# A change to a kernel

A Trainium2 kernel in raw Bass. Each change is traced through the code before it is run; then its result is given, and at the end why.

## The inputs

From the reference program:

~~~python
kernel_name = 'mk_adaln_ffn_d1_seqx_r2_9d275b'
~~~

The reference program's inputs, by name, type and shape:

~~~text
x: float32 [16, 512, 512]
fside_16xSxS_0: float32 [16, 512, 512]
cond_64: float32 [16, 64]
mask_BxS_bk0: bool [16, 512]
L0_cond_g_in: float32 [512]
L0_cond_null_attn_bias: float32 [16]
L0_cond_Wq: float32 [512, 1024]
L0_cond_Wkv: float32 [512, 128]
L0_cond_Wo: float32 [1024, 512]
L0_cond_g_out: float32 [512]
L0_ffn_norm_weight: float32 [512]
L0_ffn_router_weight: float32 [16, 512]
L0_ffn_router_bias: float32 [16]
L0_ffn_fc1_weight: float32 [16, 2048, 512]
L0_ffn_fc1_bias: float32 [16, 2048]
L0_ffn_fc2_weight: float32 [16, 512, 2048]
L0_ffn_fc2_bias: float32 [16, 512]
~~~

## The kernel

This version passes the check below. Parts that the changes do not touch are left out, as marked.

~~~python
from contextlib import ExitStack
import concourse.bass as bass
import concourse.mybir as mybir
from concourse.alu_op_type import AluOpType as ALU
F32 = mybir.dt.float32
F32R = mybir.dt.float32r
BF16 = mybir.dt.bfloat16
# ... lines 8 to 13 stand in the diff
B, S, D = 16, 512, 512
H, DH = 16, 64
E, F = 16, 2048
N = B * S
NT = N // P
QT = S // P
KD = D // P
KO = H * DH // P
CAP = N // E
CT = CAP // P
# ... lines 24 to 29 left out
NONE = NT
KCOLS = 8
DEPTH = 7
# ... lines 33 to 35 left out
ATTEND_SIGNALS = {
# ... lines 37 to 41 left out
    "q_ready": 2, "q_kept": 2, "q_turned": 2, "qT_hi_done": 2, "qT_done": 2, "null_ready": 1, "null_summed": 1,
    "max_begun": 1, "hide_ready": 1, "bias_ready": 4, "scored": 4, "biased": 4, "tile_max": 4, "max_found": 1,
    "max_ready": 1, "max_kept": 1, "alpha_ready": 1, "probs_ready": 4, "pT_turned": 4, "pT_hi_done": 4,
    "pT_done": 4, "sum_kept": 1, "sum_ready": 1, "inv_ready": 1, "weight_ready": 1, "weight_turned": 1,
# ... lines 46 to 52 stand in the diff
        self.eng, self.sem, self.base, self.n = eng, sem, base, 0
    def inc(self, instruction):
        instruction.then_inc(self.sem, 1)
        self.n += 1
    def wait(self):
        self.eng.wait_ge(self.sem, self.base + self.n)
    def step(self, instruction):
        self.inc(instruction)
        self.wait()
def f32(ap):
    return ap.bitcast(F32)
def spread(ap, shape):
    return ap.unsqueeze(len(ap.shape)).to_broadcast(shape)
def alone(eng, passed):
    eng.sem_inc(passed, 1)
def make_lists(nc, ctx, io, keep):
    with ExitStack() as scope:
        def sb(name, shape, dt=F32):
            return scope.enter_context(nc.sbuf_tensor("lists_" + name, shape, dt))
        def sem(name):
            return ctx.enter_context(nc.semaphore("lists_" + name))
# ... lines 74 to 76 left out
        seen = sb("seen", [P, NT])
        seen_pair = sb("seen_pair", [P, NT, QT])
        tri = sb("tri", [P, QT, QT])
        zero = sb("zero", [P, NT * QT])
# ... lines 81 to 102 left out
        with nc.Block() as block:
            @block.sync
            def _(sp):
                sp.dma_start(mask8[:, :], io["mask"].to_broadcast([P, N])).then_inc(mask_in, 16)
# ... lines 107 to 109 left out
                sp.dma_start(keep["null_k"][:, :], io["null_k"].to_broadcast([P, DH])).then_inc(const_in, 16)
                for name in ("g_out", "norm_w"):
                    sp.dma_start(keep[name][:, :], io[name].to_broadcast([P, D])).then_inc(const_in, 16)
                sp.dma_start(keep["null_bias"][:, :], io["null_bias"].to_broadcast([P, H])).then_inc(const_in, 16)
                sp.dma_start(keep["router_b"][:, :], io["router_b"].to_broadcast([P, E])).then_inc(const_in, 16)
# ... lines 115 to 124 left out
            def _(pool):
# ... lines 126 to 140 left out
                pool.affine_select(out=ident[:, :], in_=ident[:, :], compare_op=ALU.not_equal, fill=1.0,
                                   base=0, pattern=[[-1, P]], channel_multiplier=1).then_inc(ident_done, 1)
# ... lines 143 to 147 left out
            def _(act):
                act.wait_ge(mask_in, 16)
                nc.scalar.activation(keep["hidden"][:, 0:NT, :], mask8[:, :].rearrange("p (t j) -> p t j", j=P),
                                     ACT.Copy, bias=MASKED, scale=-MASKED).then_inc(hidden_done, 1)
                act.wait_ge(gain_in, 16)
                for n, (raw, hi, _) in enumerate(splits):
                    act.wait_ge(raw_in[n], 16)
                    for k in range(KD):
                        last = nc.scalar.activation(hi[:, k, :], raw[:, k, :], ACT.Copy, scale=g_col[:, k:k + 1])
                    last.then_inc(hi_done, 1)
                act.wait_ge(hidden_done, 1)
            @block.vector
            def _(dve):
# ... lines 161 to 166 left out
                seen4 = seen[:, :].rearrange("p (b q) -> p b q", q=QT)
                has4 = has[:, :].rearrange("p (b q) -> p b q", q=QT)
                dve.wait_ge(mask_in, 16)
                words = mask8[:, :].bitcast(I32).rearrange("p (t j) -> p t j", j=P // 4)
                step.step(nc.vector.tensor_reduce(has[:, :], words, AX_X, ALU.max))
                step.step(nc.vector.tensor_scalar(has[:, :], has[:, :], 0.0, None, ALU.is_gt))
                step.step(nc.vector.tensor_copy(seen4[:, :, 0], has4[:, :, 0]))
                for q in range(1, QT):
                    step.step(nc.vector.tensor_tensor(seen4[:, :, q], seen4[:, :, q - 1], has4[:, :, q], ALU.max))
                pair5 = seen_pair[:, :, :].rearrange("p (b q) k -> p b q k", q=QT)
                for q in range(QT):
# ... lines 178 to 184 stand in the diff
                step.step(nc.vector.tensor_tensor(begin[:, :], ranks[:, :, QT - 1], begin[:, :], ALU.subtract))
                step.step(nc.vector.tensor_tensor(carry[:, :].rearrange("p (t k) -> p t k", k=QT), ranks,
                                                  spread(begin[:, :], [P, NT, QT]), ALU.subtract))
                step.inc(nc.vector.tensor_scalar(carry[:, :], carry[:, :], 1.0, None, ALU.is_gt))
                dve.wait_ge(iotas_done, 4)
                dve.wait_ge(slots_done, 1)
                step.inc(nc.vector.tensor_scalar(diag[:, :], off_diag[:, :], 0.0, None, ALU.is_equal))
                for a in range(2):
                    step.step(nc.vector.scalar_tensor_tensor(hit_k[:, a, :], rank_k[:, :], slot[:, a:a + 1], pairs,
                                                             ALU.is_equal, ALU.mult))
# ... lines 195 to 215 left out
                step.wait()
# ... lines 217 to 221 left out
def attend(nc, ctx, io, keep):
    with ExitStack() as scope:
        def sb(name, shape, dt=F32):
            return scope.enter_context(nc.sbuf_tensor("attend_" + name, shape, dt))
        signals = keep["signals"]
        counted = [s for group in signals.values() for s in group]
        def sem(name):
            return signals[name][0]
# ... lines 230 to 244 left out
        bias = sb("bias", [P, H, P])
# ... lines 246 to 251 left out
        sums, total, kept_sum = sb("sums", [P, H]), sb("total", [P, 2, H]), sb("kept_sum", [P, H])
# ... lines 253 to 266 left out
        bank = [scope.enter_context(nc.psum_tensor(f"attend_bank{n}", [P, 512], F32)) for n in range(8)]
# ... lines 268 to 299 left out
            sems(n, 2) for n in ("pv_ready", "pv_scaled", "old_scaled", "o_ready", "oT_hi_done", "oT_done"))
        proj_ready, y_ready, y_squared, y_rooted, y_root = (
            sem(n) for n in ("proj_ready", "y_ready", "y_squared", "y_rooted", "y_root"))
# ... lines 303 to 308 stand in the diff
        wo_raw = spread_w[:, :, :, :].rearrange("p w g q -> p (w g q)").rearrange("p (k d) -> p k d", d=D)
        def half_wo(a):
            return slice(a * KO // 2, (a + 1) * KO // 2)
# ... lines 312 to 315 left out
        def turns(eng, body):
# ... lines 317 to 319 left out
            with eng.Fori(0, full) as i:
# ... lines 321 to 323 left out
        def done(eng, signal, n):
            eng.wait_ge(signal, n + 2)
        def free(eng, signal, n):
            eng.wait_ge(signal, n + 1)
        with nc.Block() as block:
            @block.sync
            def _(sp):
# ... lines 331 to 350 left out
                def load_wo(a):
                    if a == 1:
                        sp.wait_ge(wo_done, 2)
                    sp.dma_start(wo_raw, io["wo"][:, half_wo(a), :]).then_inc(wo_in, 16)
                def weights_in(n):
                    if isinstance(n, int) and n == 0:
                        sp.wait_ge(wo_done, 3)
# ... lines 358 to 372 left out
                def fill(j):
                    tiles = slice(j * NT // DEPTH, (j + 1) * NT // DEPTH)
# ... lines 375 to 412 left out
                def shift(n, out, mean, r, ready, signal):
                    done(pool, ready, n)
                    alone(pool, passed)
                    nc.gpsimd.tensor_scalar(out, mean, r, -1.0, ALU.mult, ALU.mult).then_inc(signal, 1)
# ... lines 417 to 636 left out
            def _(dve):
# ... lines 638 to 671 left out
                def begin_max(n):
# ... lines 673 to 677 left out
                    nc.vector.scalar_tensor_tensor(neg_max[:, 0, :], null_dot[:, :], -SCALE, keep["null_bias"][:, :],
                                                   ALU.mult, ALU.add).then_inc(max_begun, 1)
                def add_bias(n, c):
# ... lines 681 to 684 left out
                    nc.vector.scalar_tensor_tensor(flat(sc[:, g, :]), b_s[c][:, :], SCALE, flat(bias[:, g, :]),
                                                   ALU.mult, ALU.add).then_inc(biased[c], 1)
                def highest(n, c):
                    g = slice(c * GH, (c + 1) * GH)
                    done(dve, biased[c], n)
                    free(dve, max_found, n)
                    nc.vector.tensor_reduce(neg_tile[:, g], sc[:, g, :], AX_X, ALU.max, negate=True)\
                        .then_inc(tile_max[c], 1)
                def raise_max(n):
# ... lines 694 to 703 left out
                    nc.vector.tensor_tensor(drop[:, :], neg_new[:, :], old, ALU.subtract).then_inc(max_ready, 1)
# ... lines 705 to 709 left out
                def new_sums(n):
# ... lines 711 to 720 left out
                    nc.vector.tensor_tensor(total[:, 1, :], kept_sum[:, :], sums[:, :], ALU.add).then_inc(sum_ready, 1)
# ... lines 722 to 726 left out
                    nc.vector.tensor_tensor(new[:, 0, :, :], kept_sum[:, :].rearrange("p (g t) -> p g t", t=2),
                                            new[:, 1, :, :], ALU.mult).then_inc(weight_ready, 1)
                def scale_new(n, b):
# ... lines 730 to 732 left out
                    nc.vector.tensor_tensor(flat(spread_w[:, 1, g, :]), b_pv[b][:, :], flat(spread_w[:, 1, g, :]),
                                            ALU.mult).then_inc(pv_scaled[b], 1)
# ... lines 735 to 737 left out
                def out_rows(n):
# ... lines 739 to 741 left out
                    nc.vector.scalar_tensor_tensor(xn[:, :], y[:, :], y_r[:, :], keep["norm_w"][:, :],
                                                   ALU.mult, ALU.mult).then_inc(xn_ready, 1)
                def keep_logits(n):
# ... lines 745 to 747 left out
                    nc.vector.tensor_tensor(flat(keep["logits"][:, bass.ds(at, 1), :]), b_lg[:, 0:E],
                                            keep["router_b"][:, :], ALU.add).then_inc(logits_kept, 1)
                nc.vector.memset(state[:, 1, :, :], 0.0).then_inc(begun, 1)
                nc.vector.memset(total[:, 0, :], 1.0).then_inc(begun, 1)
                nc.vector.memset(total[:, 1, :], 1.0).then_inc(begun, 1)
# ... lines 753 to 758 left out
                nc.vector.tensor_copy(flat(state[:, 0, :, :]), null_col[:, :].to_broadcast([P, KO * P])).then_inc(begun, 1)
                dve.wait_ge(begun, 1 + CONSTANTS)
                def split_wo(a):
# ... lines 762 to 767 stand in the diff
                    if on(-2):
                        begin_max(j - 2)
                    if on(0):
# ... lines 771 to 821 left out
                    if on(-1):
                        query_parts(j - 1, 0)
                    if on(-5):
# ... lines 825 to 830 stand in the diff
                def turned(n, out, source, parts, ready, signal):
                    done(pe, ready, n)
                    for k in range(parts):
                        last = nc.tensor.transpose(out[:, k * P:(k + 1) * P], source(k), ident[:, :])
                    last.then_inc(signal, 1)
                def key_rows(n):
                    turned(n, b_kx, lambda k: k_n[:, k * P:(k + 1) * P], KD, k_normed, kx_turned)
                def query_rows(n):
                    turned(n, b_qx, lambda k: q_n[:, k * P:(k + 1) * P], KD, q_normed, qx_turned)
                def keys_values(n):
                    done(pe, kx_done, n)
                    for k in range(KD):
                        last = matmul3(nc, b_kv[:, 0:3 * DH], (kx_hi[:, k, :], kx_lo[:, k, :]),
                                       (keep["wkv_hi"][:, k, :], keep["wkv_lo"][:, k, :]), k == 0, k == KD - 1)
                    last.then_inc(kv_ready, 1)
                def keys_turned(n):
                    turned(n, b_kT, lambda k: kkv[:, 0:P], 1, kv_kept, k_turned)
                def queries(n, a):
                    done(pe, qx_done, n)
                    cols = slice(a * 512, (a + 1) * 512)
                    for k in range(KD):
                        last = matmul3(nc, b_q[a][:, :], (qx_hi[:, k, :], qx_lo[:, k, :]),
                                       (keep["wq_hi"][:, k, cols], keep["wq_lo"][:, k, cols]), k == 0, k == KD - 1)
                    last.then_inc(q_ready[a], 1)
# ... lines 855 to 857 left out
                def scores(n, c):
                    done(pe, kT_done, n)
                    done(pe, qT_done[c // 2], n)
                    for m in range(GH // 2):
                        g = c * GH // 2 + m
                        last = matmul3(nc, b_s[c][:, 2 * m * P:2 * (m + 1) * P], (qT_hi[:, g, :], qT_lo[:, g, :]),
                                       (flat(kT_hi[:, :, :]), flat(kT_lo[:, :, :])), True, True)
                    last.then_inc(scored[c], 1)
                def probs_turned(n, c):
                    turned(n, b_pT[c], lambda k: sc[:, c * GH + k, :], GH, probs_ready[c], pT_turned[c])
                def products(n, b):
# ... lines 869 to 871 left out
                    for t in range(2):
                        place = slice(DH - t * DH, 3 * DH - t * DH)
                        heads = slice(8 * b + t, 8 * b + 8, 2)
                        last = matmul3(nc, b_pv[b][:, :], (v_hi[:, place], v_lo[:, place]),
                                       (pT_hi[:, heads, :], pT_lo[:, heads, :]), t == 0, t == 1)
                    last.then_inc(pv_ready[b], 1)
# ... lines 878 to 881 left out
                def project(n):
                    if isinstance(n, int) and n == 0:
                        pe.wait_ge(wo_done, 3)
                    done(pe, oT_done[0], n)
                    done(pe, oT_done[1], n)
                    for k in range(KO):
                        last = matmul3(nc, b_o[:, :], (oT_hi[:, k, :], oT_lo[:, k, :]),
                                       (keep["wo_hi"][:, k, :], keep["wo_lo"][:, k, :]), k == 0, k == KO - 1)
                    last.then_inc(proj_ready, 1)
                def rows_turned(n):
                    turned(n, b_xnT, lambda k: xn[:, k * P:(k + 1) * P], KD, xn_ready, xn_turned)
                def logits(n):
                    done(pe, xnT_copied, n)
                    for k in range(KD):
                        last = nc.tensor.matmul(b_lg[:, 0:E], xnT[:, k, :], keep["router_wT"][:, k, :],
                                                start=(k == 0), stop=(k == KD - 1))
                    last.then_inc(logit_ready, 1)
                pe.wait_ge(begun, 1 + CONSTANTS)
                def turn(j, on, upto, edge):
# ... lines 901 to 996 left out
                    if on(-2):
                        if edge:
                            pe.wait_ge(pT_done[2], upto(-3))
                        pe.wait_ge(logits_kept, upto(-7))
# ... lines 1001 to 1033 left out
        with nc.Block() as block:
# ... lines 1035 to 1039 left out
            def _(pool):
                for s in counted[1::4]:
                    pool.sem_clear(s)
            @block.scalar
            def _(act):
                for s in counted[2::4]:
                    act.sem_clear(s)
            @block.vector
            def _(dve):
                for s in counted[3::4]:
                    dve.sem_clear(s)
def route(nc, ctx, io, keep):
# ... lines 1052 to 1086 stand in the diff
        tile_id = sb("tile_id_r", [P, NT])
        part_id = sb("part_id_r", [P, 1])
        source = sb("source", [P, NT])
# ... lines 1090 to 1112 stand in the diff
                pool.iota(same_i[:, :], [[1, P]], base=P, channel_multiplier=-1).then_inc(same_int, 1)
                pool.iota(tile_id[:, :], [[1, NT]], base=0, channel_multiplier=0,
                          allow_small_or_imprecise_dtypes=True).then_inc(iota_ready, 1)
                pool.iota(part_id[:, :], [[1, 1]], base=0, channel_multiplier=1,
                          allow_small_or_imprecise_dtypes=True).then_inc(iota_ready, 1)
                pool.iota(keep["ids_a"][:, :], [[1, 16]], base=0, channel_multiplier=0,
                          allow_small_or_imprecise_dtypes=True).then_inc(iota_ready, 1)
                pool.iota(keep["ids_b"][:, :], [[1, 32]], base=0, channel_multiplier=0,
                          allow_small_or_imprecise_dtypes=True).then_inc(iota_ready, 1)
# ... lines 1122 to 1250 stand in the diff
                step.inc(nc.vector.tensor_copy(keep["pos_a"][:, :, :], pos_p[:, :, :]))
                step.step(nc.vector.tensor_scalar(pos_i[:, :, :], pos_i[:, :, :], 31, None, ALU.bitwise_and))
                step.inc(nc.vector.tensor_copy(keep["pos_b"][:, :, :], pos_i[:, :, :]))
                step.inc(nc.vector.tensor_copy(keep["tile_ids"][:, :], tile_id[:, :]))
                step.inc(nc.vector.tensor_copy(keep["part_id"][:, :], part_id[:, :]))
                step.wait()
            @block.sync
            def _(sp):
# ... lines 1259 to 1261 left out
                sp.dma_start(keep["meta_dram"].rearrange("(t p) c -> p t c", p=P), meta[:, :, :]).then_inc(meta_out, 16)
                sp.wait_ge(meta_out, 16)
def experts(nc, ctx, io, keep):
    HALF = CAP // 2
# ... lines 1266 to 1270 left out
    with ExitStack() as scope:
        def sb(name, shape, dt=F32):
            return scope.enter_context(nc.sbuf_tensor("experts_" + name, shape, dt))
        def sem(name):
            return ctx.enter_context(nc.semaphore("experts_" + name))
        def bank(name):
            return scope.enter_context(nc.psum_tensor("experts_" + name, [P, 512], F32))
# ... lines 1278 to 1308 left out
        rows = sb("rows", [P, CT, D])
# ... lines 1310 to 1325 left out
        meta_in, rows_in, rows_id_ready, next_ready = sem("meta_in"), sem("rows_in"), sem("rows_id_ready"), sem("next_ready")
# ... lines 1327 to 1332 left out
        with nc.Block() as block:
# ... lines 1334 to 1700 left out
            def _(pe):
# ... lines 1702 to 1715 left out
                def product(target, slot, w, side, x, first, last_in):
                    for k in range(2):
# ... lines 1718 to 1721 left out
                        for i, (left, right) in enumerate(((left_hi, right_hi), (left_hi, right_lo), (left_lo, right_hi))):
                            last = nc.tensor.matmul(target[:, 0:HALF], left, right, start=first and k == 0 and i == 0,
                                                    stop=last_in and k == 1 and i == 2, skip_group_check=True)
                    last.then_inc(product_done, 1)
                def fc2(e, q, f, c):
# ... lines 1727 to 1729 left out
                    cols = slice(c * P, (c + 1) * P)
                    last = matmul3(nc, b_y[c][:, :], (h_hi[:, slot, f, cols], h_lo[:, slot, f, cols]),
# ... lines 1732 to 1799 left out
                with pe.Fori(0, E - 1) as e:
                    side = pe.snap(e % 2)
                    for q in range(1, Q):
                        after_c0, after_p4, turned = None, None, None
                        if q in (4, 5):
                            after_c0 = lambda: turn_next(e + 1, (q - 4) * 2, e * Q + q)
                            if q == 5:
                                turned = lambda: pe.wait_ge(t_ready, (e + 1) * 8 + 1)
                            after_p4 = lambda: turn_next(e + 1, (q - 4) * 2 + 1, e * Q + q)
                        elif q == 6:
                            after_c0 = lambda: list_after(e + 2)
                            turned = lambda: pe.wait_ge(t_ready, (e + 1) * 8 + 5)
# ... lines 1812 to 1820 left out
def program(nc, io):
    ctx = ExitStack()
    with ctx:
        def sb(name, shape, dt=F32):
            return ctx.enter_context(nc.sbuf_tensor(name, shape, dt))
# ... lines 1826 to 1832 stand in the diff
            "meta_dram": nc.dram_tensor("meta_dram", [N, META], F32).ap(),
            "weight_dram": nc.dram_tensor("weight_dram", [4 * KO, P], F32).ap(),
            "kl_dram": nc.dram_tensor("kl_dram", [NPAIR, KCOLS], I32).ap(),
        }
        with ExitStack() as scope:
            def sa(name, shape, dt=F32):
                return scope.enter_context(nc.sbuf_tensor(name, shape, dt))
# ... lines 1840 to 1852 left out
            keep["signals"] = {name: [scope.enter_context(nc.semaphore(f"attend_{name}{k}")) for k in range(n)]
# ... lines 1854 to 1904 left out
~~~

## The check

Each version is built for the chip and then run in the instruction-level simulator with its race detector on. The run must end, and the outputs must be finite and agree with the reference within bounds. A version can fail by a data race, a semaphore race, a deadlock, NaN or inf, wrong values, a read of memory that it has not written, or a refusal by the build. The simulator fills memory that was never written with NaN and refuses most reads of bytes that still belong to an earlier tile. The race detector takes semaphore waits and drains, with what follows from them, as order. Queue order serves between TensorE's matmuls and transposes, except in the row-tile case below; on another engine it does not order a compute instruction's write after an earlier compute instruction's read, whatever the distance. It also counts as data races, when nothing orders them, two engines on one PSUM bank and 32-partition quadrant, reads included; two matmuls from different row tiles of one tiling mode into one bank and quadrant; and two Pool instructions in which different Q7 cores both read or both write the same 16 partitions, the cores being counted from each operand's start partition. A wait on an engine's compute instruction covers its earlier compute instructions. Most reads of SBUF or PSUM bytes last written under another tensor's name are refused, padding included.

## Change 1, to the kernel above

~~~diff
--- before.py
+++ after.py
@@ -8,6 +8,8 @@
 I32 = mybir.dt.int32
 U32 = mybir.dt.uint32
 U8 = mybir.dt.uint8
+I16 = mybir.dt.int16
+U16 = mybir.dt.uint16
 ACT = mybir.ActivationFunctionType
 AX_X = mybir.AxisListType.X
 P = 128
@@ -46,7 +48,7 @@
     "weight_copied": 1, "pv_ready": 2, "pv_scaled": 2, "old_scaled": 2, "o_ready": 2, "oT_hi_done": 2,
     "oT_done": 2, "proj_ready": 1, "y_ready": 1, "y_squared": 1, "y_rooted": 1, "y_root": 1, "xn_ready": 1,
     "xn_turned": 1, "xnT_copied": 1, "logit_ready": 1, "logits_kept": 1, "null_in": 1, "begun": 1, "passed": 1,
-    "wo_in": 1, "wo_hi_done": 1, "wo_done": 1,
+    "wo_in": 1, "wo_hi_done": 1, "wo_done": 1, "elsewhere": 1,
 }
 class Count:
     def __init__(self, eng, sem, base=0):
@@ -178,7 +180,7 @@
                     step.step(nc.vector.tensor_tensor(pair5[:, :, q, :], has4,
                                                       tri[:, q, :].unsqueeze(1).to_broadcast([P, B, QT]), ALU.mult))
                 pairs = seen_pair[:, :, :].rearrange("p t k -> p (t k)")
-                step.inc(nc.vector.tensor_copy(keep["seen"][:, :], seen[:, :]))
+                step.inc(nc.vector.tensor_scalar(keep["unseen"][:, :], seen[:, :], -1.0, 1.0, ALU.mult, ALU.add))
                 step.step(nc.vector.tensor_tensor_scan(rank_k[:, :], pairs, zero[:, :], 0.0, ALU.add, ALU.add))
                 ranks = rank_k[:, :].rearrange("p (t k) -> p t k", k=QT)
                 step.step(nc.vector.tensor_reduce(begin[:, :], seen_pair[:, :, :], AX_X, ALU.add))
@@ -303,6 +305,7 @@
         xn_ready, xn_turned, xnT_copied, logit_ready, logits_kept = (
             sem(n) for n in ("xn_ready", "xn_turned", "xnT_copied", "logit_ready", "logits_kept"))
         wo_in, wo_hi_done, wo_done = sem("wo_in"), sem("wo_hi_done"), sem("wo_done")
+        elsewhere = sem("elsewhere")
         null_in, begun, passed = sem("null_in"), sem("begun"), sem("passed")
         CONSTANTS = 9
         ident, half = keep["ident"], keep["half"]
@@ -762,6 +765,15 @@
                     dve.wait_ge(wo_hi_done, a + 2)
                     nc.vector.tensor_tensor(keep["wo_lo"][:, half_wo(a), :], wo_raw, f32(keep["wo_hi"][:, half_wo(a), :]),
                                             ALU.subtract).then_inc(wo_done, 1)
+                def logits_elsewhere(n):
+                    done(dve, logits_kept, n)
+                    spare = bias[:, 0:NT * E // P, :].rearrange("p h j -> p (h j)").rearrange("p (t e) -> p t e", e=E)
+                    nc.vector.tensor_tensor(spare, keep["logits"][:, NONE, :].unsqueeze(1).to_broadcast([P, NT, E]),
+                                            spread(keep["unseen"][:, :], [P, NT, E]), ALU.mult).then_inc(elsewhere, 1)
+                    dve.wait_ge(elsewhere, 2)
+                    nc.vector.tensor_tensor(keep["logits"][:, 0:NT, :], keep["logits"][:, 0:NT, :], spare, ALU.add)\
+                        .then_inc(elsewhere, 1)
+                    dve.wait_ge(elsewhere, 3)
                 def turn(j, on, upto, edge):
                     if edge and on(0) and 0 < j < 3:
                         split_wo(j - 1)
@@ -825,6 +837,8 @@
                         out_stats(j - 5)
                     if on(-7):
                         keep_logits(j - 7)
+                    if edge and not on(-3) and on(-4):
+                        logits_elsewhere(j - 7)
                 turns(dve, turn)
             @block.tensor
             def _(pe):
@@ -1052,35 +1066,55 @@
     J = NT // (P // E)
     L = P // E
     W = J * P
+    HW = W // 2
+    ROUNDS = 16
+    HALVES = ROUNDS // 2
+    CUT = 384
+    UNIT = 2.0 ** -16
     with ExitStack() as scope:
+        scope.enter_context(nc.allow_low_precision(reason="counts are whole numbers up to 1024"))
         def sb(name, shape, dt=F32):
             return scope.enter_context(nc.sbuf_tensor("route_" + name, shape, dt))
         def sem(name):
             return ctx.enter_context(nc.semaphore("route_" + name))
         def bank(name):
             return scope.enter_context(nc.psum_tensor("route_" + name, [P, 512], F32))
-        lg = sb("lg", [P, J, L, E])
-        gate = sb("gate", [P, J, L, E])
-        stand_in = sb("stand_in", [P, J, L, E])
-        unseen = sb("unseen", [P, NT])
+        gate = sb("gate", [P, NT, E])
         row_max = sb("row_max", [P, NT])
         row_sum = sb("row_sum", [P, NT])
+        none_sum = sb("none_sum", [P, NT])
+        lg = sb("lg", [P, J, L, E])
         val = sb("val", [P, W])
-        flag = sb("flag", [P, W])
+        mirror = sb("mirror", [P, W], I32)
+        key = sb("key", [P, W], I32)
+        low = sb("low", [P, W])
+        rest = sb("rest", [P, W])
+        reached_d = sb("reached_d", [P, W + CUT], BF16)
+        reached_a = sb("reached_a", [P, W + W - CUT], BF16)
+        count_d = sb("count_d", [P, 4], F32R)
+        count_a = sb("count_a", [P, 4], F32R)
+        none4 = sb("none4", [P, 4])
+        ladder = sb("ladder", [P, 4])
+        bound = sb("bound", [P, 4])
+        limit = [sb("limit_hi", [P, 4]), sb("limit_lo", [P, 4])]
+        next_limit = sb("next_limit", [P, 4])
+        met = sb("met", [P, 4])
+        steps = sb("steps", [P, 1])
+        base = sb("base", [P, 1])
+        found = [sb("found_hi", [P, 1]), sb("found_lo", [P, 1])]
         greater = sb("greater", [P, W])
         equal = sb("equal", [P, W])
-        rank = sb("rank", [P, W])
+        rank_g = sb("rank_g", [P, W])
+        rank_e = sb("rank_e", [P, W])
+        place_e = sb("place_e", [P, W])
+        flag = sb("flag", [P, W])
         zero = sb("zero", [P, W])
-        count = sb("count", [P, 1])
-        cand = sb("cand", [P, 1], I32)
-        undo = sb("undo", [P, 1], I32)
-        bit_f = sb("bit_f", [P, 1])
-        bit_i = sb("bit_i", [P, 1], I32)
-        need = sb("need", [P, 1])
+        share = sb("share", [P, 1])
         same_i = sb("same_i", [P, P], I32)
         same = sb("same", [P, P])
+        same_r = sb("same_r", [P, P], F32R)
+        same_h = sb("same_h", [P, P], F32R)
         before = sb("before", [P, P])
-        taken = sb("taken", [P, J, L, E])
         pos_f = sb("pos_f", [P, EP, NT])
         pos_i = sb("pos_i", [P, EP, NT], I32)
         pos_p = sb("pos_p", [P, EP, NT], I32)
@@ -1090,23 +1124,29 @@
         meta = sb("meta", [P, NT, META])
         b_val = [bank("b_val0"), bank("b_val1")]
         b_pos = [bank("b_pos0"), bank("b_pos1")]
-        b_cnt, b_gt, b_eq, b_sel = bank("b_cnt"), bank("b_gt"), bank("b_eq"), bank("b_sel")
-        lg_ready, val_turned, val_ready = sem("lg_ready"), sem("val_turned"), sem("val_ready")
+        b_met, b_gt, b_eq = bank("b_met"), bank("b_gt"), bank("b_eq")
+        lg_ready = sem("lg_ready")
+        val_turned, val_ready, key_ready, low_ready = sem("val_turned"), sem("val_ready"), sem("key_ready"), sem("low_ready")
         iota_ready, same_int, same_ready, before_ready = (
             sem("iota_ready"), sem("same_int"), sem("same_ready"), sem("before_ready"))
-        counted, summed, exp_ready, shifted = sem("counted"), sem("summed"), sem("exp_ready"), sem("shifted")
-        gt_counted, eq_counted, sel_counted = sem("gt_counted"), sem("eq_counted"), sem("sel_counted")
-        gt_summed, eq_summed, sel_summed = sem("gt_summed"), sem("eq_summed"), sem("sel_summed")
+        counted_d, counted_a, summed = sem("counted_d"), sem("counted_a"), sem("summed")
+        limit_ready, next_ready, met_ready, rest_ready = (
+            sem("limit_ready"), sem("next_ready"), sem("met_ready"), sem("rest_ready"))
+        shifted, exp_ready = sem("shifted"), sem("exp_ready")
+        gt_ranked, eq_ranked, gt_summed, eq_summed = (
+            sem("gt_ranked"), sem("eq_ranked"), sem("gt_summed"), sem("eq_summed"))
         pos_ready, pos_turned, meta_ready, meta_out = (
             sem("pos_ready"), sem("pos_turned"), sem("meta_ready"), sem("meta_out"))
-        r_step, r_bit = sem("r_step"), sem("r_bit")
-        BITS, UNROLL = 31, 10
-        def by_tile(ap):
-            return ap.rearrange("p (l j) e -> p j l e", j=J)
-        def by_tile1(ap):
-            return ap.rearrange("p (l j) -> p j l", j=J)
-        def over_experts(ap):
-            return by_tile1(ap).unsqueeze(3).to_broadcast([P, J, L, E])
+        r_step, r_soft = sem("r_step"), sem("r_soft")
+        by_row = keep["logits"][:, 0:NT, :].rearrange("p (l j) e -> p j l e", j=J)
+        high = key[:, :].bitcast(I16).rearrange("p (w two) -> p w two", two=2)[:, :, 1]
+        low_bits = key[:, :].bitcast(U16).rearrange("p (w two) -> p w two", two=2)[:, :, 0]
+        def searched(r):
+            return high if r < HALVES else rest[:, :]
+        def step_of(r):
+            return 4.0 ** (HALVES - 1 - r) if r < HALVES else UNIT * 4.0 ** (ROUNDS - 1 - r)
+        def limits(r):
+            return limit[0] if r < HALVES else limit[1]
         with nc.Block() as block:
             @block.gpsimd
             def _(pool):
@@ -1122,129 +1162,192 @@
                 pool.memset(zero[:, :], 0.0).then_inc(iota_ready, 1)
                 pool.memset(meta[:, :, :], 0.0).then_inc(iota_ready, 1)
                 pool.memset(pos_f[:, E:EP, :], -1.0).then_inc(iota_ready, 1)
+                pool.memset(share[:, :], -(CAP + 1.0) / L).then_inc(iota_ready, 1)
                 pool.wait_ge(same_ready, 1)
                 pool.affine_select(out=before[:, :], in_=same[:, :], compare_op=ALU.is_gt, fill=0.0, base=0,
                                    pattern=[[1, P]], channel_multiplier=-1).then_inc(before_ready, 1)
             @block.tensor
             def _(pe):
-                pe.wait_ge(lg_ready, 1)
                 for j in range(J):
+                    if j % 4 == 0:
+                        pe.wait_ge(lg_ready, j // 4 + 1)
                     last = nc.tensor.transpose(b_val[j // 4][:, (j % 4) * P:(j % 4 + 1) * P],
                                                lg[:, j, :, :].rearrange("p l e -> p (l e)"), keep["ident"][:, :])
-                last.then_inc(val_turned, 1)
-                pe.wait_ge(same_ready, 1)
-                with pe.Fori(0, BITS + 1) as i:
-                    pe.wait_ge(counted, i + 1)
-                    nc.tensor.matmul(b_cnt[:, 0:1], same[:, :], count[:, :], start=True, stop=True).then_inc(summed, 1)
-                pe.wait_ge(gt_counted, 1)
-                nc.tensor.matmul(b_gt[:, 0:1], same[:, :], count[:, :], start=True, stop=True).then_inc(gt_summed, 1)
+                    if j % 4 == 3:
+                        last.then_inc(val_turned, 1)
+                pe.wait_ge(same_ready, 3)
+                for r in range(ROUNDS):
+                    pe.wait_ge(counted_a, 2 * (r + 1))
+                    nc.tensor.matmul(b_met[:, 0:4], same_h[:, :], count_a[:, :], start=True, stop=False)
+                    pe.wait_ge(counted_d, 2 * (r + 1))
+                    nc.tensor.matmul(b_met[:, 0:4], same_r[:, :], count_d[:, :], start=False, stop=True).then_inc(summed, 1)
                 pe.wait_ge(before_ready, 1)
-                pe.wait_ge(eq_counted, 1)
-                nc.tensor.matmul(b_eq[:, 0:1], before[:, :], rank[:, W - 1:W], start=True, stop=True).then_inc(eq_summed, 1)
-                pe.wait_ge(sel_counted, 1)
-                nc.tensor.matmul(b_sel[:, 0:1], before[:, :], rank[:, W - 1:W], start=True, stop=True).then_inc(sel_summed, 1)
-                pe.wait_ge(pos_ready, 1)
+                pe.wait_ge(iota_ready, 8)
+                nc.tensor.matmul(b_gt[:, 0:1], same[:, :], share[:, :], start=True, stop=False)
+                nc.tensor.matmul(b_eq[:, 0:1], same[:, :], share[:, :], start=True, stop=False)
+                pe.wait_ge(gt_ranked, 1)
+                nc.tensor.matmul(b_gt[:, 0:1], before[:, :], rank_g[:, W - 1:W], start=False, stop=True).then_inc(gt_summed, 1)
+                nc.tensor.matmul(b_eq[:, 0:1], same[:, :], rank_g[:, W - 1:W], start=False, stop=False)
+                pe.wait_ge(eq_ranked, 1)
+                nc.tensor.matmul(b_eq[:, 0:1], before[:, :], rank_e[:, W - 1:W], start=False, stop=True).then_inc(eq_summed, 1)
                 for j in range(J):
+                    if j % 4 == 0:
+                        pe.wait_ge(pos_ready, j // 4 + 1)
                     last = nc.tensor.transpose(b_pos[j // 4][:, (j % 4) * P:(j % 4 + 1) * P],
                                                flag[:, j * P:(j + 1) * P], keep["ident"][:, :])
-                last.then_inc(pos_turned, 1)
+                    if j % 4 == 3:
+                        last.then_inc(pos_turned, 1)
             @block.scalar
             def _(act):
-                act.wait_ge(val_turned, 1)
                 for a in range(2):
-                    last = nc.scalar.activation(val[:, a * 512:(a + 1) * 512], b_val[a][:, :], ACT.Copy)
-                last.then_inc(val_ready, 1)
-                act.wait_ge(shifted, 1)
-                nc.scalar.activation(gate[:, :, :, :], gate[:, :, :, :], ACT.Exp).then_inc(exp_ready, 1)
+                    act.wait_ge(val_turned, a + 1)
+                    nc.scalar.activation(val[:, a * HW:(a + 1) * HW], b_val[a][:, :], ACT.Copy).then_inc(val_ready, 1)
+                act.wait_ge(key_ready, 2)
+                for r in range(ROUNDS):
+                    act.wait_ge(limit_ready, r + 1)
+                    for k, cols, out in ((1, slice(0, W), slice(0, W)), (3, slice(CUT, W), slice(W, 2 * W - CUT))):
+                        nc.scalar.activation(reached_a[:, out], searched(r)[:, cols], ACT.Sign, bias=limits(r)[:, k:k + 1],
+                                             scale=-1.0, accum_out=count_a[:, k:k + 1]).then_inc(counted_a, 1)
+                    if r == 1:
+                        nc.scalar.activation(low[:, :], low_bits, ACT.Copy, scale=UNIT).then_inc(low_ready, 1)
+                    elif r == 6:
+                        act.wait_ge(shifted, 4)
+                        nc.scalar.activation(gate[:, :, :], gate[:, :, :], ACT.Exp).then_inc(exp_ready, 1)
             @block.vector
             def _(dve):
                 step = Count(dve, r_step)
-                logits = by_tile(keep["logits"][:, 0:NT, :])
-                none = keep["logits"][:, NONE, :].unsqueeze(1).unsqueeze(1).to_broadcast([P, J, L, E])
-                step.step(nc.vector.tensor_scalar(unseen[:, :], keep["seen"][:, :], -1.0, 1.0, ALU.mult, ALU.add))
-                step.inc(nc.vector.tensor_tensor(lg[:, :, :, :], logits, over_experts(keep["seen"][:, :]), ALU.mult))
-                step.step(nc.vector.tensor_tensor(stand_in[:, :, :, :], none, over_experts(unseen[:, :]), ALU.mult))
-                nc.vector.tensor_tensor(lg[:, :, :, :], lg[:, :, :, :], stand_in[:, :, :, :], ALU.add).then_inc(lg_ready, 1)
+                soft = Count(dve, r_soft)
+                def tiles(a, n):
+                    return slice(a * NT // n, (a + 1) * NT // n)
+                rows = lg[:, :, :, :].rearrange("p j l e -> p (j l) e")
+                def highest(a):
+                    soft.inc(nc.vector.tensor_reduce(row_max[:, tiles(a, 2)], rows[:, tiles(a, 2), :], AX_X, ALU.max))
+                def shift(a):
+                    soft.wait()
+                    t = tiles(a, 4)
+                    nc.vector.tensor_tensor(gate[:, t, :], rows[:, t, :], spread(row_max[:, t], [P, NT // 4, E]),
+                                            ALU.subtract).then_inc(shifted, 1)
+                def total(a):
+                    dve.wait_ge(exp_ready, 1)
+                    t = tiles(a, 2)
+                    soft.inc(nc.vector.tensor_reduce(row_sum[:, t], gate[:, t, :], AX_X, ALU.add))
+                def invert():
+                    soft.wait()
+                    soft.inc(nc.vector.reciprocal(row_sum[:, :], row_sum[:, :]))
+                def normalise(a):
+                    soft.wait()
+                    t = tiles(a, 4)
+                    soft.inc(nc.vector.tensor_tensor(gate[:, t, :], gate[:, t, :], spread(row_sum[:, t], [P, NT // 4, E]),
+                                                     ALU.mult))
+                def rows_of_tiles():
+                    dve.wait_ge(iota_ready, 8)
+                    soft.inc(nc.vector.tensor_scalar(source[:, :], tile_id[:, :], -1.0, float(NONE), ALU.mult, ALU.add))
+                    soft.wait()
+                    soft.inc(nc.vector.tensor_tensor(source[:, :], source[:, :], keep["unseen"][:, :], ALU.mult))
+                beside = {0: (highest, 0), 1: (highest, 1), 2: (shift, 0), 3: (shift, 1), 4: (shift, 2), 5: (shift, 3),
+                          8: (total, 0), 9: (total, 1), 10: (invert,), 11: (normalise, 0), 12: (normalise, 1),
+                          13: (normalise, 2), 14: (normalise, 3), 15: (rows_of_tiles,)}
+                def search(r):
+                    last_hi, last_lo = r == HALVES - 1, r == ROUNDS - 1
+                    now, data = limits(r), searched(r)
+                    dve.wait_ge(limit_ready, r + 1)
+                    for k, cols, out in ((2, slice(0, W), slice(0, W)), (3, slice(0, CUT), slice(W, W + CUT))):
+                        nc.vector.tensor_scalar(reached_d[:, out], data[:, cols], now[:, k:k + 1], None, ALU.is_ge, ALU.add,
+                                                accum_out=count_d[:, k:k + 1]).then_inc(counted_d, 1)
+                    if last_hi or last_lo:
+                        nc.vector.tensor_scalar(base[:, :], now[:, 0:1], step_of(r) / 2, None, ALU.add).then_inc(next_ready, 1)
+                    else:
+                        nc.vector.tensor_scalar(next_limit[:, :], ladder[:, :], step_of(r + 1), now[:, 0:1],
+                                                ALU.mult, ALU.add).then_inc(next_ready, 1)
+                    if r in beside:
+                        task, *which = beside[r]
+                        task(*which)
+                    dve.wait_ge(summed, r + 1)
+                    nc.vector.scalar_tensor_tensor(met[:, :], b_met[:, 0:4], 0.0, bound[:, :], ALU.add, ALU.is_ge,
+                                                   accum_out=steps[:, :]).then_inc(met_ready, 1)
+                    dve.wait_ge(next_ready, r + 1)
+                    dve.wait_ge(met_ready, r + 1)
+                    if last_hi or last_lo:
+                        step.step(nc.vector.scalar_tensor_tensor(found[r // HALVES][:, :], steps[:, :], step_of(r), base[:, :],
+                                                                 ALU.mult, ALU.add))
+                    else:
+                        nc.vector.scalar_tensor_tensor(now[:, :], steps[:, :].to_broadcast([P, 4]), step_of(r),
+                                                       next_limit[:, :], ALU.mult, ALU.add).then_inc(limit_ready, 1)
+                for a in range(2):
+                    js = slice(a * J // 2, (a + 1) * J // 2)
+                    nc.vector.tensor_copy(lg[:, js, :, :], by_row[:, js, :, :]).then_inc(lg_ready, 1)
                 dve.wait_ge(same_int, 1)
                 step.step(nc.vector.tensor_scalar(same_i[:, :], same_i[:, :], E - 1, None, ALU.bitwise_and))
                 nc.vector.tensor_scalar(same[:, :], same_i[:, :], 0.0, None, ALU.is_equal).then_inc(same_ready, 1)
-                dve.wait_ge(lg_ready, 1)
-                rows = lg[:, :, :, :].rearrange("p j l e -> p (j l) e")
-                gates = gate[:, :, :, :].rearrange("p j l e -> p (j l) e")
-                step.step(nc.vector.tensor_reduce(row_max[:, :], rows, AX_X, ALU.max))
-                nc.vector.tensor_tensor(gates, rows, spread(row_max[:, :], [P, NT, E]), ALU.subtract).then_inc(shifted, 1)
-                def reach(limit):
-                    nc.vector.tensor_scalar(flag[:, :], val[:, :], limit, None, ALU.is_ge, ALU.add,
-                                            accum_out=count[:, :]).then_inc(counted, 1)
-                dve.wait_ge(val_ready, 1)
-                reach(0.0)
-                step.inc(nc.vector.memset(bit_f[:, :], float(1 << BITS)))
-                step.inc(nc.vector.memset(bit_i[:, :], 1 << (BITS - 1)))
-                dve.wait_ge(summed, 1)
-                step.step(nc.vector.tensor_scalar(undo[:, :], b_cnt[:, 0:1], float(CAP), -1.0, ALU.is_lt, ALU.mult))
-                nc.vector.tensor_scalar(cand[:, :], undo[:, :], 1 << (BITS - 1), None, ALU.bitwise_xor)\
-                    .then_inc(r_bit, 1)
-                def next_bit(i):
-                    dve.wait_ge(r_bit, 1 + i * 4)
-                    reach(cand[:, :].bitcast(F32))
-                    nc.vector.tensor_scalar(bit_f[:, :], bit_f[:, :], 0.5, None, ALU.mult).then_inc(r_bit, 1)
-                    nc.vector.tensor_scalar(bit_i[:, :], bit_i[:, :], 1, None, ALU.logical_shift_right).then_inc(r_bit, 1)
-                    dve.wait_ge(summed, i + 2)
-                    dve.wait_ge(r_bit, 1 + i * 4 + 2)
-                    nc.vector.tensor_scalar(undo[:, :], b_cnt[:, 0:1], float(CAP), bit_f[:, :], ALU.is_lt, ALU.mult)\
-                        .then_inc(r_bit, 1)
-                    dve.wait_ge(r_bit, 1 + i * 4 + 3)
-                    nc.vector.scalar_tensor_tensor(cand[:, :], undo[:, :], bit_i[:, :], cand[:, :],
-                                                   ALU.bitwise_xor, ALU.bitwise_xor).then_inc(r_bit, 1)
-                with dve.Fori(0, BITS // UNROLL) as i:
-                    for n in range(UNROLL):
-                        next_bit(i * UNROLL + n)
-                for n in range(BITS // UNROLL * UNROLL, BITS):
-                    next_bit(n)
-                dve.wait_ge(r_bit, 1 + BITS * 4)
-                limit = cand[:, :].bitcast(F32)
-                nc.vector.tensor_scalar(greater[:, :], val[:, :], limit, None, ALU.is_gt, ALU.add,
-                                        accum_out=count[:, :]).then_inc(gt_counted, 1)
-                step.step(nc.vector.tensor_scalar(equal[:, :], val[:, :], limit, None, ALU.is_equal))
-                dve.wait_ge(iota_ready, 7)
-                nc.vector.tensor_tensor_scan(rank[:, :], equal[:, :], zero[:, :], 0.0, ALU.add, ALU.add)\
-                    .then_inc(eq_counted, 1)
+                step.inc(nc.vector.memset(none4[:, :], 0.0))
+                for k in range(4):
+                    step.inc(nc.vector.memset(ladder[:, k:k + 1], float(k)))
+                step.inc(nc.vector.memset(bound[:, 0:1], 3.0e38))
+                step.inc(nc.vector.memset(bound[:, 1:2], CAP - L * W / 2.0))
+                step.inc(nc.vector.memset(bound[:, 2:3], float(CAP)))
+                step.inc(nc.vector.memset(bound[:, 3:4], CAP - L * (W - CUT) / 2.0))
+                dve.wait_ge(same_ready, 1)
+                nc.vector.tensor_copy(same_r[:, :], same[:, :]).then_inc(same_ready, 1)
+                nc.vector.tensor_scalar(same_h[:, :], same[:, :], -0.5, None, ALU.mult).then_inc(same_ready, 1)
+                step.wait()
+                step.inc(nc.vector.tensor_copy(count_d[:, :], none4[:, :]))
+                step.inc(nc.vector.tensor_copy(count_a[:, :], none4[:, :]))
+                step.inc(nc.vector.tensor_scalar(limit[1][:, :], ladder[:, :], step_of(HALVES), -UNIT / 2,
+                                                 ALU.mult, ALU.add))
+                step.wait()
+                nc.vector.tensor_scalar(limit[0][:, :], ladder[:, :], step_of(0), -32768.5,
+                                        ALU.mult, ALU.add).then_inc(limit_ready, 1)
+                for a in range(2):
+                    cols = slice(a * HW, (a + 1) * HW)
+                    dve.wait_ge(val_ready, a + 1)
+                    step.step(nc.vector.tensor_scalar(mirror[:, cols], val[:, cols].bitcast(I32), 31, 0x7FFFFFFF,
+                                                      ALU.arith_shift_right, ALU.bitwise_and))
+                    nc.vector.tensor_tensor(key[:, cols], mirror[:, cols], val[:, cols].bitcast(I32), ALU.bitwise_xor)\
+                        .then_inc(key_ready, 1)
+                dve.wait_ge(key_ready, 2)
+                for r in range(HALVES):
+                    search(r)
+                dve.wait_ge(low_ready, 1)
+                nc.vector.scalar_tensor_tensor(rest[:, :], high, found[0][:, :], low[:, :], ALU.subtract, ALU.add)\
+                    .then_inc(limit_ready, 1)
+                for r in range(HALVES, ROUNDS):
+                    search(r)
+                edge = found[1]
+                step.step(nc.vector.tensor_scalar(greater[:, :], rest[:, :], edge[:, :], None, ALU.is_gt))
+                nc.vector.tensor_tensor_scan(rank_g[:, :], greater[:, :], zero[:, :], 0.0, ALU.add, ALU.add)\
+                    .then_inc(gt_ranked, 1)
+                step.step(nc.vector.tensor_scalar(equal[:, :], rest[:, :], edge[:, :], None, ALU.is_equal))
+                nc.vector.tensor_tensor_scan(rank_e[:, :], equal[:, :], zero[:, :], 0.0, ALU.add, ALU.add)\
+                    .then_inc(eq_ranked, 1)
                 dve.wait_ge(gt_summed, 1)
-                step.step(nc.vector.tensor_scalar(need[:, :], b_gt[:, 0:1], -1.0, float(CAP), ALU.mult, ALU.add))
+                step.inc(nc.vector.scalar_tensor_tensor(flag[:, :], rank_g[:, :], b_gt[:, 0:1], greater[:, :],
+                                                        ALU.add, ALU.mult))
                 dve.wait_ge(eq_summed, 1)
-                step.step(nc.vector.tensor_tensor(need[:, :], need[:, :], b_eq[:, 0:1], ALU.subtract))
-                step.step(nc.vector.scalar_tensor_tensor(flag[:, :], rank[:, :], need[:, :], equal[:, :],
-                                                         ALU.is_le, ALU.mult))
-                step.step(nc.vector.tensor_tensor(flag[:, :], flag[:, :], greater[:, :], ALU.add))
-                nc.vector.tensor_tensor_scan(rank[:, :], flag[:, :], zero[:, :], 0.0, ALU.add, ALU.add)\
-                    .then_inc(sel_counted, 1)
-                dve.wait_ge(exp_ready, 1)
-                step.step(nc.vector.tensor_reduce(row_sum[:, :], gates, AX_X, ALU.add))
-                step.step(nc.vector.reciprocal(row_sum[:, :], row_sum[:, :]))
-                step.inc(nc.vector.tensor_tensor(gates, gates, spread(row_sum[:, :], [P, NT, E]), ALU.mult))
-                dve.wait_ge(sel_summed, 1)
-                nc.vector.scalar_tensor_tensor(flag[:, :], rank[:, :], b_sel[:, 0:1], flag[:, :], ALU.add, ALU.mult)\
-                    .then_inc(pos_ready, 1)
-                step.step(nc.vector.tensor_scalar(source[:, :], tile_id[:, :], -float(NONE), None, ALU.add))
-                step.step(nc.vector.tensor_tensor(source[:, :], source[:, :], keep["seen"][:, :], ALU.mult))
-                step.step(nc.vector.tensor_scalar(source[:, :], source[:, :], float(NONE), float(P), ALU.add, ALU.mult))
+                step.step(nc.vector.scalar_tensor_tensor(place_e[:, :], rank_e[:, :], b_eq[:, 0:1], equal[:, :],
+                                                         ALU.add, ALU.mult))
+                for a in range(2):
+                    cols = slice(a * HW, (a + 1) * HW)
+                    nc.vector.tensor_tensor(flag[:, cols], flag[:, cols], place_e[:, cols], ALU.add).then_inc(pos_ready, 1)
+                step.step(nc.vector.tensor_tensor(source[:, :], source[:, :], tile_id[:, :], ALU.add))
+                step.step(nc.vector.tensor_scalar(source[:, :], source[:, :], float(P), None, ALU.mult))
                 step.inc(nc.vector.tensor_scalar(meta[:, :, E].bitcast(I32), source[:, :], part_id[:, :], None, ALU.add))
-                dve.wait_ge(pos_turned, 1)
+                soft.wait()
                 for a in range(2):
+                    dve.wait_ge(pos_turned, a + 1)
+                    held = gate[:, tiles(a, 2), :].rearrange("p t e -> p (t e)")
+                    step.inc(nc.vector.scalar_tensor_tensor(held, b_pos[a][:, :], 0.0, held, ALU.is_lt, ALU.mult))
                     turned = b_pos[a][:, :].rearrange("p (j l e) -> p j l e", l=L, e=E)
-                    js = slice(a * J // 2, (a + 1) * J // 2)
-                    step.inc(nc.vector.tensor_scalar(taken[:, js, :, :], turned, 0.0, None, ALU.is_gt))
                     for j in range(J // 2):
                         out = pos_f[:, 0:E, :].rearrange("p e (l j) -> p j l e", j=J)[:, a * J // 2 + j, :, :]
-                        step.inc(nc.vector.tensor_scalar(out, turned[:, j, :, :], -1.0, None, ALU.add))
+                        step.inc(nc.vector.tensor_scalar(out, turned[:, j, :, :], float(CAP), None, ALU.add))
                 step.wait()
-                step.step(nc.vector.tensor_tensor(gate[:, :, :, :], gate[:, :, :, :], taken[:, :, :, :], ALU.mult))
-                step.step(nc.vector.tensor_reduce(row_sum[:, :], gates, AX_X, ALU.add))
-                step.step(nc.vector.tensor_scalar(row_max[:, :], row_sum[:, :], 0.0, None, ALU.is_equal))
-                step.step(nc.vector.tensor_tensor(row_sum[:, :], row_sum[:, :], row_max[:, :], ALU.add))
+                step.step(nc.vector.tensor_reduce(row_sum[:, :], gate[:, :, :], AX_X, ALU.add))
+                step.step(nc.vector.tensor_scalar(none_sum[:, :], row_sum[:, :], 0.0, None, ALU.is_equal))
+                step.step(nc.vector.tensor_tensor(row_sum[:, :], row_sum[:, :], none_sum[:, :], ALU.add))
                 step.step(nc.vector.reciprocal(row_sum[:, :], row_sum[:, :]))
-                nc.vector.tensor_tensor(meta[:, :, 0:E].rearrange("p (l j) e -> p j l e", j=J), gate[:, :, :, :],
-                                        row_sum[:, :].rearrange("p (j l) -> p j l", j=J).unsqueeze(3)
+                nc.vector.tensor_tensor(meta[:, :, 0:E].rearrange("p (l j) e -> p j l e", j=J),
+                                        gate[:, :, :].rearrange("p (j l) e -> p j l e", l=L),
+                                        row_sum[:, :].rearrange("p (j l) -> p j l", l=L).unsqueeze(3)
                                         .to_broadcast([P, J, L, E]), ALU.mult).then_inc(meta_ready, 1)
                 step.step(nc.vector.tensor_copy(pos_i[:, :, :], pos_f[:, :, :]))
                 step.step(nc.vector.tensor_scalar(pos_p[:, :, :], pos_i[:, :, :], 5, None, ALU.arith_shift_right))
@@ -1826,7 +1929,7 @@
         keep = {
             "ident": sb("ident", [P, P]),
             "logits": sb("logits", [P, NT + 1, E]),
-            "seen": sb("seen_tiles", [P, NT]),
+            "unseen": sb("unseen_tiles", [P, NT]),
             "x_copied": ctx.enter_context(nc.semaphore("x_copied")),
             "xn_filled": ctx.enter_context(nc.semaphore("xn_filled")),
             "xn_dram": nc.dram_tensor("xn_dram", [(NT + 1) * P, D], F32).ap(),
~~~

### Trace

1. Hunks in order.
   - I16 and U16 dtypes are added.
   - `"elsewhere": 1` joins the attend signals.
   - `keep["unseen"]` replaces the copy of `seen`.
   - `logits_elsewhere` uses `bias` as scratch and rewrites `keep["logits"][:, 0:NT, :]` in one tail turn.
   - The route buffers are redrawn: `key`, `low`, `rest`, `reached_d/a`, `count_d/a` (F32R), limits and ranks. Banks become `b_met`, `b_gt`, `b_eq`.
   - Pool adds `share`. PE, ACT and DVE get a 16-round radix-4 search, positions offset by -513, and softmax pieces between rounds.
   - `seen_tiles` becomes `unseen_tiles`.

2. `unseen`: `tensor_scalar(keep["unseen"], seen, -1.0, 1.0, mult, add)` gives 1 - seen. `seen` was completed by `step.step` calls, and the readers sit in later blocks on the same engine behind `step` waits. That is ordered.

3. `elsewhere`: signals appear to rest at 1, since `done` waits n+2 and `wo_done` waits 2 and 3 after one and two increments. The waits for 2 and 3 match one and two increments. The scratch is 64*16/128 = 8 of the 16 rows of `bias`, 1024 elements, which fits.

4. Does writing `bias` race with its last use? The turn has `not on(-3) and on(-4)`, the tail, with bias users at earlier stages. `add_bias` increments `biased[c]`, and `highest` waits `done(dve, biased[c], n)` on DVE. The reads are waited and no later pair writes it, as far as the printed stages show.

5. Are the logits ready in that turn? If the last index is L, then j = L+4 and `keep_logits` has reached L-3. `done(dve, logits_kept, j - 7)` waits for that one. Entries L-2..L are stored later. A late seen tile has unseen = 0, so the sum leaves it alone and the later store overwrites it, after the wait for `elsewhere` 3. Correctness needs the NONE entry at or before L-3, and zero logits in unseen tiles. The list order and the fill are in left-out lines. The old `logits*seen` already needed finite contents there. No printed line contradicts the order.

6. Shapes: NT=64, J=8, L=8, W=1024, CAP=512. There are seven banks where there were eight. SBUF growth is a few 4 KiB rows against removed rows; the total cannot be formed. Route semaphores go from 23 to 28.

7. Keys: `mirror` = (bits >> 31) & 0x7FFFFFFF, and `key` = mirror ^ bits is order-preserving as int32. The Trainium skill's DVE scalar-operand page states that a bit-vector immediate is a raw 32-bit pattern, so 0x7FFFFFFF does not round. `high` is the signed upper half and `low_bits` the unsigned lower half.

8. Search arithmetic, r=0: limits are -32768.5, -16384.5, -0.5, 16383.5. ACT sums Sign(limit - data) = W' - 2*reached, and `same_h` (-0.5) gives reached - L*W'/2. The bounds for columns 1 and 3 subtract 8*1024/2 and 8*640/2. Column 3 adds the DVE part over 0..383. Column 0 has bound 3e38 and is never met. Half offsets keep Sign from zero. At r=7 the step is 1, `base` = now0 + 0.5 and `found_hi` is an integer. `rest` is then exact near [0,1); larger distances round but stay on their side. Round 8 has step 1/4, round 15 has step 2^-16. The counts are small whole numbers.

9. Counters: `limit_ready` is 1 at first, 8 after r=6, 9 after `rest`, 16 after r=14. Round r waits r+1, so r=7 sees 8, r=8 sees 9, r=15 sees 16. `next_ready` and `met_ready` gain one per round. PE waits 2(r+1) on both counts.

10. Overwrites across rounds: can `count_a` or the limits change under a reader? ACT round r+1 needs `limit_ready`, which DVE raises after `summed`, which PE raises after reading both counts. DVE rewrites `now` after `summed`, hence after ACT's bias reads, and after its own `next_ready` and `met_ready`. PE restarts `b_met` only after that chain, so DVE's read is complete. `reached_d` and `reached_a` are covered likewise.

11. Deadlock: ACT at r=6 waits `shifted` 4, raised by DVE in rounds 2..5 before their `summed` waits. DVE waits `exp_ready` at r=8, after ACT left r=6. `low` is made after r=1. No cycle.

12. First reads: zeros of `count_d/a` come from `none4` behind `step.wait()`; `limit[1]` is written before `limit_ready` 1. `iota_ready` 8 is the old 7 plus `share`, waited by DVE in round 15 before `zero` is scanned, and by PE before `share`. `same_ready` 3 covers `same_r` and `same_h`.

13. Positions: 8*(-513/8) = -513. Greater rows get rank-513 in -512..-1. Equal rows add the total of greater ones, so surplus ties become >= 0. `is_lt 0` selects. `pos_f` = value + 512: selected 0..511, others >= 512, whose shift by 5 is >= 16 and meets no id in 0..15.

14. PSUM halves: `pos_ready` 1 and 2 release disjoint `flag` columns; PE fills `b_pos[1]` while DVE reads `b_pos[0]`, different banks. `held` takes 32 tiles by 16 = 512 columns in (j l) order, as `b_pos[a]`. One PSUM tensor per DVE instruction. `source` = (64 - t)*unseen + t is right.

15. Legality: fp32 PSUM writes, Pool on SBUF only, F32R operands written as F32R; reduced-precision outputs sit under `allow_low_precision`.

16. No fault is established. The riskiest access is `logits_elsewhere` reading the NONE row three entries before the end; `done(dve, logits_kept, n)` closes it if NONE comes early in the list. The forecast is a pass, with wrong values as the main alternative.

Verdict before the run: it passes the check (chance of passing: 70 in 100).

### Result

The version passed the check. It also gave the right result on a Trainium2 chip.

## Why change 1 passed

A near version failed with a data race:

~~~text
RaceCondition: Single-core race (core 0)
READ(attend_bias) without proper synchronization with prior op WRITE(attend_bias) which is DVE instruction #736, but this READ is only synchronized with DVE instructions through #735.
Prior Instruction I-5220 : DVE TensorTensor wait:S[attend_logits_kept0]>=R[DVE_tmp_4724] out=[dt.float32@attend_bias_set:[[2048, 128], [1, 1024]]] in=[dt.float32@logits_set+1024:[[1040, 128], [0, 64], [1, 16]], dt.float32@unseen_tiles_set:[[64, 128], [1, 64], [0, 16]]] op=AluOpType.mult  update:S[attend_elsewhere0]++1
[cut]
~~~

From that version to this one:

~~~diff
--- before.py
+++ after.py
@@ -771,8 +771,8 @@
                     nc.vector.tensor_tensor(spare, keep["logits"][:, NONE, :].unsqueeze(1).to_broadcast([P, NT, E]),
                                             spread(keep["unseen"][:, :], [P, NT, E]), ALU.mult).then_inc(elsewhere, 1)
-                    dve.wait_ge(elsewhere, 1)
+                    dve.wait_ge(elsewhere, 2)
                     nc.vector.tensor_tensor(keep["logits"][:, 0:NT, :], keep["logits"][:, 0:NT, :], spare, ALU.add)\
                         .then_inc(elsewhere, 1)
-                    dve.wait_ge(elsewhere, 2)
+                    dve.wait_ge(elsewhere, 3)
                 def turn(j, on, upto, edge):
                     if edge and on(0) and 0 < j < 3:
~~~

The easiest place to break is the pair of DVE instructions in `logits_elsewhere`. The first writes `spare`, a view of `bias`, and raises `elsewhere`; the second reads `spare`. The code shows that attend signals start from 1: `done` waits for `n + 2`, and `wo_done` is awaited at 2 and 3 after one and two increments. So the multiply brings `elsewhere` to 2 and the add to 3, and `dve.wait_ge(elsewhere, 2)` and `dve.wait_ge(elsewhere, 3)` each wait for the instruction just issued.

The near version waited for 1 and 2. Its first wait was met before the multiply finished, so the add was ordered only "through #735". The message names the multiply as the prior write, #736, to `attend_bias`; the unsynchronized read is likely the add's read of `spare`. Its second wait, for 2, could be met by the multiply alone and so did not await the add.

The deciding rule comes from the VectorE skill page and the message: queue order does not make a same-engine read after write safe, so with no drain between the two a semaphore count that includes the write must be awaited. What the near version does on a chip is not run.

The trace in hindsight. The forecast was right. Step 3 decided it: it derived the rest value of 1 from `done` and `wo_done` and matched the waits 2 and 3 to one and two increments. Step 16 names the NONE row as the riskiest access, while the near version broke on the count that step 3 had closed. Steps 4 and 5 rested on left-out lines: the other `bias` users, the place of NONE in the list and zero logits in unseen tiles. Step 6 could not form the space total. The pass settles these for this version and the inputs run; the correct chip result supports the values.

To carry over. When a change adds a semaphore to a group whose signals start above zero, count each new wait from that starting value, so that a wait between two VectorE instructions includes the write just issued.
